# A change to a kernel

A Trainium2 kernel in Tile for eight cores. Each change is traced through the code before it is run; then its result is given, and at the end why.

## The inputs

From the reference program:

~~~python
kernel_name = 'mk_hybrid_d1_jaxref_r8_95f911'
~~~

The reference program's inputs, by name, type and shape, before any split over the cores:

~~~text
L0_attn_a_x: bfloat16 [2, 1024, 128]
L0_attn_a_W_kv_down: bfloat16 [128, 128]
L0_attn_a_W_k_up: bfloat16 [128, 128]
L0_attn_a_W_v_up: bfloat16 [128, 128]
L0_attn_a_W_q: bfloat16 [128, 128]
L0_attn_a_W_q_rope: bfloat16 [128, 32]
L0_attn_a_W_k_rope: bfloat16 [128, 32]
L0_attn_a_W_o: bfloat16 [128, 128]
L0_attn_b_qkv_weights: bfloat16 [128, 384]
L0_ffn_router_w: bfloat16 [8, 128]
L0_ffn_w1: bfloat16 [8, 128, 512]
L0_ffn_b1: bfloat16 [8, 512]
L0_ffn_w2: bfloat16 [8, 512, 128]
L0_ffn_b2: bfloat16 [8, 128]
~~~

## The kernel

This version passes the check below.

~~~python
import numpy as np
import ml_dtypes
from concourse import mybir
import concourse.bass as bass
BF = mybir.dt.bfloat16
F32 = mybir.dt.float32
AF = mybir.ActivationFunctionType
ALU = mybir.AluOpType
AX = mybir.AxisListType
EPS = 1e-5
CAP = 257
GROUPS = [list(range(8))]
def input_shard_spec():
    return {"L0_attn_a_x": ("core_a", None, None)}
def _bf(a):
    return np.ascontiguousarray(np.asarray(a, dtype=np.float32).astype(ml_dtypes.bfloat16))
def _constants():
    p = np.arange(128)
    ident = np.eye(128)
    s2 = np.zeros((128, 128))
    for a in range(2):
        for b in range(2):
            for r in range(32):
                s2[64 + 32 * a + r, 64 + 32 * b + r] = 1
    mid = np.eye(128) - 1.0 / 128
    blk = (p[:, None] // 64 == p[None, :] // 64) * 1.0
    hma = np.where(p[:, None] < 64, (p[:, None] // 8 == np.arange(8)[None, :]), 1.0)
    hmb = (p[:, None] % 16 == np.arange(16)[None, :]) * 1.0
    cst = np.concatenate([ident, s2, mid, blk, hma, hmb], axis=1)
    inv = 1.0 / 10000.0 ** (np.arange(0, 32, 2, dtype=np.float32) / 32)
    inv = inv.astype(np.float32)
    f = np.concatenate([inv, inv])
    def table(t, head):
        ang = (t.astype(np.float32)[None, :] * f[:, None]).astype(np.float32)
        return np.concatenate([np.full((64, len(t)), head), np.cos(ang), np.sin(ang)], axis=0)
    kt = table(np.arange(1024), 1.0)
    m = np.arange(256)
    per_core, causal = [], []
    for c in range(4):
        t = 128 * (m // 32) + 4 * (m % 32) + c
        causal.append(np.concatenate([(np.arange(1024)[None, :] <= t[128 * a:128 * a + 128][:, None]) * 1.0 for a in range(2)], axis=1))
        mask = (p[:, None] <= 4 * np.arange(32)[None, :] + c) * 1.0
        pick = (p[:, None] < 16) * (p[:, None] % 8 == 2 * c + p[None, :] // 64) * 1.0
        own = (p[:, None] == 4 * np.arange(32)[None, :] + c) * 1.0
        per_core.append(np.concatenate([table(t, 0.0), mask, pick, own], axis=1))
    j = p % 64
    q = 1.0 / 64
    cf = np.stack([j * q, j * q**2 - q, -q + 0 * j, j * q**3 - q**2, -q**2 + 0 * j,
                   (p < 64) * q**3, (p >= 64) * q**3, (p == 0) * 1.0, (p == 64) * 1.0,
                   np.full(128, EPS), np.full(128, -0.5)] + [np.full(128, -0.5)] * 5, axis=1)
    return _bf(cst), _bf(kt), _bf(np.stack(per_core)), _bf(np.stack(causal)), np.ascontiguousarray(cf.astype(np.float32))
def kernel(tc, ins, outs):
    nc = tc.nc
    x = ins["L0_attn_a_x"]
    out = outs[0]
    cst_np, kt_np, pc_np, ca_np, cf_np = _constants()
    cst_d = nc.inline_tensor(cst_np, name="cst")
    kt_d = nc.inline_tensor(kt_np, name="ktab")
    pc_d = nc.inline_tensor(pc_np, name="percore")
    ca_d = nc.inline_tensor(ca_np, name="causal")
    cf_d = nc.inline_tensor(cf_np, name="cf")
    pid = nc.partition_id()
    c = pid % 4
    r0 = (pid // 4) * 4
    with tc.sbuf_pool(name="sb", bufs=1) as sb, \
            tc.sbuf_pool(name="wk", bufs=2) as wk, \
            tc.psum_pool(name="big", bufs=6) as big, \
            tc.psum_pool(name="sm", bufs=2) as sm, \
            tc.manual_schedule():
        def t(shape, dt, name):
            return sb.tile(shape, dt, name=name)
        def w(shape, dt, name, bufs=2):
            return wk.tile(shape, dt, name=name, bufs=bufs)
        def ps(shape, dt=F32):
            return sm.tile(shape, dt, name="ps")
        def psbig(shape, dt=F32):
            return big.tile(shape, dt, name="pb")
        early = [True]
        def ph(shape, dt=F32):
            return psbig(shape, dt) if early[0] else ps(shape, dt)
        V, A, P, PE = nc.vector, nc.scalar, nc.gpsimd, nc.tensor
        xb = t([128, 8, 128], BF, "xb")
        xv = x[0].rearrange("(a p) d -> p a d", p=128)
        cst = t([128, 536], BF, "cst_s")
        wd = t([128, 128], BF, "wd")
        fr = t([128, 320], BF, "fr")
        wq = t([128, 160], BF, "wq")
        kt = t([128, 1024], BF, "kt")
        pc = t([128, 448], BF, "pc")
        cf = t([128, 16], F32, "cf")
        nc.sync.dma_start(out=xb[:, 0:4, :], in_=xv[:, 0:4, :])
        A.dma_start(out=wd[:], in_=ins["L0_attn_a_W_kv_down"][:, :])
        A.dma_start(out=cst[:], in_=cst_d[:, :])
        zer = t([128, 512], BF, "zer")
        V.memset(zer[:], 0.0)
        epst = t([128, 1], F32, "epst")
        V.memset(epst[:], EPS)
        dum = t([128, 1], F32, "dum")
        P.dma_start(out=wq[:, 0:128], in_=ins["L0_attn_a_W_q"][:, :])
        P.dma_start(out=wq[:, 128:160], in_=ins["L0_attn_a_W_q_rope"][:, :])
        A.dma_start(out=fr[:, 0:128], in_=ins["L0_attn_a_W_k_up"][:, :])
        A.activation(out=dum[:], in_=epst[:], func=AF.Sqrt)
        A.dma_start(out=fr[:, 128:160], in_=ins["L0_attn_a_W_k_rope"][:, :])
        A.dma_start(out=fr[:, 192:320], in_=ins["L0_attn_a_W_v_up"][:, :])
        nc.sync.dma_start(out=xb[:, 4:8, :], in_=xv[:, 4:8, :])
        nc.sync.dma_start(out=pc[:], in_=pc_d[bass.ds(c, 1), :, :].rearrange("o p f -> p (o f)"))
        nc.sync.dma_start(out=kt[:, 0:512], in_=kt_d[:, 0:512])
        nc.sync.dma_start(out=kt[:, 512:1024], in_=kt_d[:, 512:1024])
        nc.sync.dma_start(out=cf[:], in_=cf_d[:, :])
        wo = t([128, 128], BF, "wo")
        nc.sync.dma_start(out=wo[:], in_=ins["L0_attn_a_W_o"][:, :])
        rw = t([8, 128], BF, "rw")
        nc.sync.dma_start(out=rw[:], in_=ins["L0_ffn_router_w"][:, :])
        w1 = t([128, 8, 512], BF, "w1")
        w1b = t([127, 8, 512], BF, "w1b")
        w1d = ins["L0_ffn_w1"]
        nc.sync.dma_start(out=w1[0:127, :, :], in_=w1d[:, 0:127, :].rearrange("e d h -> d e h"))
        nc.sync.dma_start(out=w1[127:128, :, :], in_=ins["L0_ffn_b1"][:, :].unsqueeze(0))
        nc.sync.dma_start(out=w1b[:], in_=w1d[:, 127:128, :].rearrange("e o h -> o e h").broadcast_to([127, 8, 512]))
        wqkv = t([128, 384], BF, "wqkv")
        nc.sync.dma_start(out=wqkv[:], in_=ins["L0_attn_b_qkv_weights"][:, :])
        tril = t([128, 2, 1024], BF, "tril")
        nc.sync.dma_start(out=tril[:], in_=ca_d[bass.ds(c, 1), :, :].rearrange("o p (a f) -> p (o a) f", a=2))
        w2 = t([128, 8, 4, 128], BF, "w2")
        nc.sync.dma_start(out=w2[:], in_=ins["L0_ffn_w2"][:, :, :].rearrange("e (k p) d -> p e k d", k=4))
        b2 = t([1, 8, 128], BF, "b2")
        nc.sync.dma_start(out=b2[:], in_=ins["L0_ffn_b2"][:, :].unsqueeze(0))
        ident, s2, mid, blk = (cst[:, 128 * i:128 * i + 128] for i in range(4))
        hmas, hmbs = cst[:, 512:520], cst[:, 520:536]
        mask, pick, own = pc[:, 256:288], pc[0:16, 288:416], pc[:, 416:448]
        wqa = t([128, 2, 128], BF, "wqa")
        wqr = t([128, 128], BF, "wqr")
        P.memset(wqa[:], 0.0)
        P.memset(wqr[:], 0.0)
        va = t([128, 8, 16, 9], BF, "va")
        P.memset(va[:, :, :, 8:9], 1.0)
        hma = t([128, 8, 128], BF, "hma")
        hmb = t([128, 16, 128], BF, "hmb")
        ones = t([128, 128], BF, "ones")
        identf = t([128, 128], F32, "identf")
        onesf = t([128, 128], F32, "onesf")
        pt = [t([128, 4, 16, 128], BF, "pt0"), t([128, 8, 16, 128], BF, "pt1")]
        zf = [t([128, 128], BF, f"zf{i}") for i in range(2)]
        nh = t([128, 4], F32, "nh")
        V.memset(nh[:], -0.5)
        def rstd(mv, n, name):
            ve = w([128, n], F32, "ve" + name)
            V.tensor_scalar_add(ve[:], mv[:, :, 1], EPS)
            r = w([128, n], F32, "rs" + name)
            P.tensor_tensor(r[:], ve[:], nh[:, 0:n], ALU.pow)
            return r
        def stats(srcs, name):
            n = len(srcs)
            st = w([128, n, 6], F32, "st" + name)
            mv = w([128, n, 2], F32, "mv" + name)
            for a, s in enumerate(srcs):
                V.bn_stats(st[:, a, :], s)
            for a in range(n):
                V.bn_aggr(mv[:, a, :], st[:, a, :])
            return mv
        warm = psbig([128, 512])
        def fill(n, dst=None):
            for _ in range(n):
                PE.matmul((warm if dst is None else dst)[:], lhsT=zer[:, 0:128], rhs=zer[:], start=True, stop=True)
        fill(6)
        tp = ps([128, 128], BF)
        PE.transpose(tp[:], wd[:], ident)
        wdT = t([128, 128], BF, "wdT")
        A.copy(wdT[:], tp[:])
        P.tensor_copy(wqr[:, 64:96], wq[:, 128:160])
        P.tensor_copy(wqr[:, 112:128], wq[:, 128:144])
        P.tensor_copy(wqa[:, :, 0:64], wq[:, 0:128].rearrange("p (g f) -> p g f", g=2))
        P.tensor_copy(hma[:], hmas.unsqueeze(2).broadcast_to([128, 8, 128]))
        V.tensor_scalar_mul(wqr[:, 96:112], wq[:, 144:160], -1.0)
        mv0 = stats([xb[:, a, :] for a in range(4)], "x0")
        sd = w([128, 4], F32, "sd")
        A.activation(out=sd[:], in_=mv0[:, :, 1], func=AF.Sqrt, bias=epst[:])
        r0_ = w([128, 4], F32, "r0_")
        V.reciprocal(r0_[:], sd[:])
        P.tensor_scalar_mul(fr[:, 160:176], fr[:, 144:160], -1.0)
        P.tensor_copy(fr[:, 176:192], fr[:, 128:144])
        A.activation(out=dum[:], in_=sd[:, 0:1], func=AF.Exp)
        fill(5)
        fp = ps([128, 320])
        PE.matmul(fp[:], lhsT=wdT[:], rhs=fr[:], start=True, stop=True)
        wka = t([128, 2, 128], BF, "wka")
        wva = t([128, 128], BF, "wva")
        A.copy(wka[:, :, 0:64], fp[:, 0:128].rearrange("p (g f) -> p g f", g=2))
        A.copy(wka[:, :, 64:128], fp[:, 128:192].unsqueeze(1).broadcast_to([128, 2, 64]))
        A.copy(wva[:], fp[:, 192:320])
        ztA = t([128, 1024], BF, "ztA")
        ka = t([128, 2, 1024], BF, "ka")
        zo = t([128, 2, 128], BF, "zo")
        qa = [t([128, 2, 8, 128], BF, f"qa{i}") for i in range(2)]
        zz = [t([128, 4, 128], BF, f"zz{q}") for q in range(2)]
        def z_norm(q, mv, r, a, eng):
            eng.tensor_scalar(zz[q][:, a, :], xb[:, 4 * q + a, :], mv[:, a, 0:1], r[:, a:a + 1], ALU.subtract, ALU.mult)
        def own_z(hf, eng_copy):
            tz = ph([128, 128])
            for i in range(4):
                PE.matmul(tz[:, 32 * i:32 * i + 32], lhsT=zz[hf][:, i, :], rhs=own, start=(i == 0), stop=(i == 3), skip_group_check=True)
            eng_copy(zo[:, hf, :], tz[:])
        def q_proj(hf):
            qp = ps([128, 128])
            PE.matmul(qp[:], lhsT=wqr[:], rhs=zo[:, hf, :], start=True, stop=True)
            pr = w([128, 128], BF, "pr")
            V.tensor_mul(pr[:], qp[:], pc[:, 128 * hf:128 * hf + 128])
            return pr
        def q_sum(hf, pr, eng_copy):
            qp2 = ps([128, 2, 128])
            for g in range(2):
                PE.matmul(qp2[:, g, :], lhsT=wqa[:, g, :], rhs=zo[:, hf, :], start=(g == 0), stop=False, skip_group_check=True)
            for g in range(2):
                PE.matmul(qp2[:, g, :], lhsT=s2, rhs=pr[:], start=False, stop=True, skip_group_check=True)
            qb = w([128, 2, 128], BF, "qb")
            eng_copy(qb[:], qp2[:])
            return qb
        def q_expand(hf, qb, u, g=None):
            for gg in (range(2) if g is None else (g,)):
                V.tensor_mul(qa[hf][:, gg, :, 64 * u:64 * u + 64], qb[:, gg, 64 * u:64 * u + 64].unsqueeze(1).broadcast_to([128, 8, 64]), hma[:, :, 0:64])
        def k_first():
            kp = ph([128, 2, 128])
            for g in range(2):
                PE.matmul(kp[:, g, :], lhsT=wka[:, g, :], rhs=ztA[:, 0:128], start=True, stop=True)
            V.tensor_mul(ka[:, :, 0:128], kp[:], kt[:, 0:128].unsqueeze(1).broadcast_to([128, 2, 128]))
        def k_rest(g):
            kp = ph([128, 384])
            PE.matmul(kp[:], lhsT=wka[:, g, :], rhs=ztA[:, 128:512], start=True, stop=True)
            V.tensor_mul(ka[:, g, 128:512], kp[:], kt[:, 128:512])
        def z_trans(q, eng_copy):
            tz = ps([128, 4, 128], BF)
            for a in range(4):
                PE.transpose(tz[:, a, :], zz[q][:, a, :], ident)
            eng_copy(ztA[:, 512 * q:512 * q + 512], tz[:].rearrange("p a f -> p (a f)"))
        def k_proj(q, g):
            kp = ph([128, 512])
            PE.matmul(kp[:], lhsT=wka[:, g, :], rhs=ztA[:, 512 * q:512 * q + 512], start=True, stop=True)
            V.tensor_mul(ka[:, g, 512 * q:512 * q + 512], kp[:], kt[:, 512 * q:512 * q + 512])
        def v_proj(q, eng_copy):
            vp = ph([128, 4, 128])
            for a in range(4):
                J = 4 * q + a
                PE.matmul(vp[:, a, :], lhsT=ztA[:, 128 * J:128 * J + 128], rhs=wva[:], start=True, stop=True)
            eng_copy(va[:, 4 * q:4 * q + 4, :, 0:8], vp[:].rearrange("p a (h f) -> p a h f", h=16))
        def drain(*gens):
            live = list(gens)
            while live:
                live = [g for g in live if next(g, StopIteration) is not StopIteration]
        fill(3)
        for a in range(4):
            z_norm(0, mv0, r0_, a, V)
        z_trans(0, A.copy)
        own_z(0, A.copy)
        mv1 = stats([xb[:, 4 + a, :] for a in range(4)], "x1")
        r1_ = rstd(mv1, 4, "x")
        fill(1)
        pr = q_proj(0)
        fill(1)
        qb = q_sum(0, pr, A.copy)
        fill(1)
        k_first()
        fill(3)
        q_expand(0, qb, 0)
        q_expand(0, qb, 1)
        for a in range(4):
            z_norm(1, mv1, r1_, a, V)
        k_rest(0)
        def pool_fills():
            for J, n in ((1, 32), (2, 64), (3, 96)):
                P.memset(pt[0][:, J, :, 0:n], 0.0)
            P.memset(ones[:], 1.0)
            P.memset(onesf[:], 1.0)
            for J, n in ((1, 32), (2, 64), (3, 96)):
                P.memset(pt[1][:, J + 4, :, 0:n], 0.0)
            for i in range(2):
                P.memset(zf[i][:, 127:128], 1.0)
        pool_fills()
        wqb = t([128, 128], BF, "wqb")
        wkb = t([128, 8, 2, 32], BF, "wkb")
        def pool_late():
            P.tensor_copy(identf[:], ident)
            P.tensor_copy(hmb[:], hmbs.unsqueeze(2).broadcast_to([128, 16, 128]))
            P.tensor_copy(wqb[:].rearrange("d (b h) -> d b h", b=8), wqkv[:, 0:128].rearrange("d (h b) -> d b h", b=8))
            P.memset(wkb[:], 0.0)
            for par in range(2):
                P.tensor_copy(wkb[:, :, par, 16 * par:16 * par + 16], wqkv[:, 128:256].rearrange("d (h j) -> d j h", j=8))
        early[0] = False
        class Attn:
            def __init__(self, k_lhsT, q_rhs, scale, pre=None):
                self.k, self.q, self.scale, self.pre = k_lhsT, q_rhs, scale, pre
                self.units = []
                for hf in range(2):
                    b = 4 * hf
                    tri = [("p", b, 0), ("p", b, 2), ("p", b + 1, 2), ("s", b + 1, b + 3), ("p", b + 2, 2)]
                    full = [("p", J, il) for J in range(b) for il in (0, 2)]
                    done = [[], [b], [], [b + 1], [b + 2, b + 3]] + [[J] if il else [] for _, J, il in full]
                    for (kind, J, o), d in zip(tri + full, done):
                        if kind == "p":
                            msk = [(J, o)] if J == b + o else []
                            self.units.append((hf, ("p", J, o, 0), [], []))
                            self.units.append((hf, ("p", J, o, 1), msk, d))
                        else:
                            self.units.append((hf, ("s", J, J - b, 0), [(J, J - b)], []))
                            self.units.append((hf, ("s", o, o - b, 0), [(o, o - b)], d))
                self.acc = [None, None]
                self.bank = [None, None]
                self.n = [0, 0]
            def front(self, idx):
                hf, (kind, J, o, g), _, _ = self.units[idx]
                P_ = pt[hf]
                if kind == "p":
                    s = psbig([128, 8, 64])
                    PE.matmul(s[:], lhsT=self.k(g, J), rhs=self.q(hf, g, 32 * o, 64), start=True, stop=True)
                    A.activation(out=P_[:, J, 8 * g:8 * g + 8, 32 * o:32 * o + 64], in_=s[:], func=AF.Exp, scale=self.scale)
                else:
                    s = psbig([128, 16, 32])
                    for g in range(2):
                        PE.matmul(s[:, 8 * g:8 * g + 8, :], lhsT=self.k(g, J), rhs=self.q(hf, g, 32 * o, 32), start=True, stop=True)
                    A.activation(out=P_[:, J, :, 32 * o:32 * o + 32], in_=s[:], func=AF.Exp, scale=self.scale)
            def domask(self, idx):
                hf, _, msk, _ = self.units[idx]
                for JJ, il in msk:
                    sl = pt[hf][:, JJ, :, 32 * il:32 * il + 32]
                    V.tensor_mul(sl, sl, mask.unsqueeze(1).broadcast_to([128, 16, 32]))
            def back(self, idx):
                hf, _, _, dn = self.units[idx]
                nJ = 4 if hf == 0 else 8
                for J in dn:
                    if self.acc[hf] is None:
                        self.bank[hf] = ph([128, 512])
                        self.acc[hf] = self.bank[hf][:, 0:144].rearrange("p (h f) -> p h f", h=16)
                    acc = self.acc[hf]
                    first = self.n[hf] == 0
                    self.n[hf] += 1
                    for h in range(16):
                        PE.matmul(acc[:, h, :], lhsT=pt[hf][:, J, h, :], rhs=va[:, J, h, :], start=(first and h == 0), stop=(self.n[hf] == nJ), skip_group_check=True)
                return self.n[hf] == nJ and dn
            def run(self, sides, post):
                N = len(self.units)
                self.av = 0
                for idx in range(N):
                    self.front(idx)
                    if idx > 1:
                        self.domask(idx - 2)
                    if idx % 2:
                        sides[:] = [g for g in sides if next(g, StopIteration) is not StopIteration]
                    lag = 6 if idx < 20 else 4 if idx < 28 else 3
                    while self.av <= idx - lag:
                        if self.back(self.av):
                            sides.append(post(0))
                        self.av += 1
                drain(*sides)
        rT = t([128, 8], BF, "rT")
        rawT = t([128, 128], BF, "rawT")
        xr = [t([128, 128], F32, f"xr{i}") for i in range(2)]
        x2 = [t([128, 128], F32, f"x2{i}") for i in range(2)]
        def router_weights():
            tpr = ps([128, 8], BF)
            PE.transpose(tpr[:], rw[:], ident[0:8, 0:8])
            rT0 = t([128, 8], BF, "rT0")
            V.tensor_copy(rT0[:], tpr[:])
            yield
            rp2 = ps([128, 8])
            PE.matmul(rp2[:], lhsT=mid, rhs=rT0[:], start=True, stop=True)
            V.tensor_scalar_mul(rT[:], rp2[:], 0.5)
            yield
        def w1_prep():
            for e in range(8):
                V.tensor_sub(w1[0:127, e], w1[0:127, e], w1b[:, e])
                yield
        base_e = t([128, 1], F32, "base_e")
        V.memset(base_e[:], float(np.e))
        fl = t([1, 4], mybir.dt.int32, "fl")
        GE = (mybir.EngineType.PE, mybir.EngineType.DVE, mybir.EngineType.Pool, mybir.EngineType.SP, mybir.EngineType.Activation)
        def guard_start(rec):
            ok = w([128, 16], F32, "ok")
            V.tensor_scalar(ok[:], rec[:], 1e-25, None, ALU.is_ge)
            okb = w([128, 16], BF, "okb")
            V.scalar_tensor_tensor(okb[:], rec[:], 1e15, ok[:], ALU.is_le, ALU.mult)
            return okb
        def guard_count(okb):
            cn = ps([128, 16])
            PE.matmul(cn[:], lhsT=ones[:], rhs=okb[:], start=True, stop=True)
            return cn
        def guard_end(cn, slot):
            cs = w([1, 1], F32, "cs")
            V.tensor_reduce(cs[:], cn[0:1, :], axis=AX.X, op=ALU.add)
            V.tensor_scalar(fl[0:1, slot:slot + 1], cs[:], 2047.5, None, ALU.is_lt)
        def guarded(slot, body):
            flag = nc.values_load(fl[0:1, slot:slot + 1], engines=GE, min_val=0, max_val=1, skip_runtime_bounds_check_because="a comparison's 0 or 1")
            with tc.If(flag > 0, preferred_fallthrough_block=False):
                body()
        fb_s = t([128, 1024], F32, "fb_s")
        fb_n = t([128, 1024], F32, "fb_n")
        fb_p = t([128, 1024], BF, "fb_p")
        fb_t = t([128, 8, 128], BF, "fb_t")
        fb_m = t([128, 4], F32, "fb_m")
        def safe_attention(bank, hf, q_of, k_of, nheads, v_of, ob_of, scale, neg):
            n = 4 + 4 * hf
            L = 128 * n
            with tc.For_i(0, nheads, iteration_sync="staggered") as h:
                for u in range(n // 4):
                    cols = slice(512 * u, 512 * u + 512)
                    PE.matmul(bank[:], lhsT=q_of(h), rhs=k_of(cols), start=True, stop=True)
                    V.scalar_tensor_tensor(fb_s[:, cols], bank[:], scale, tril[:, hf, cols], ALU.mult, ALU.mult)
                    V.tensor_scalar(fb_n[:, cols], tril[:, hf, cols], neg, -neg, ALU.mult, ALU.add)
                    V.tensor_add(fb_s[:, cols], fb_s[:, cols], fb_n[:, cols])
                V.tensor_reduce(fb_m[:, 0:1], fb_s[:, 0:L], axis=AX.X, op=ALU.max)
                V.tensor_scalar(fb_s[:, 0:L], fb_s[:, 0:L], fb_m[:, 0:1], -200.0, ALU.subtract, ALU.max)
                P.tensor_tensor(fb_n[:, 0:L], base_e[:].broadcast_to([128, L]), fb_s[:, 0:L], ALU.pow)
                V.tensor_copy(fb_p[:, 0:L], fb_n[:, 0:L])
                V.tensor_reduce(fb_m[:, 1:2], fb_p[:, 0:L], axis=AX.X, op=ALU.add)
                V.reciprocal(fb_m[:, 2:3], fb_m[:, 1:2])
                for u in range(n // 4):
                    for J in range(4):
                        PE.matmul(bank[:, 128 * J:128 * J + 128], lhsT=fb_p[:, 128 * (4 * u + J):128 * (4 * u + J) + 128], rhs=ident, start=True, stop=True)
                    V.tensor_copy(fb_t[:, 4 * u:4 * u + 4], bank[:].rearrange("p (j q) -> p j q", j=4))
                for J in range(n):
                    PE.matmul(bank[:, 0:8], lhsT=fb_t[:, J, :], rhs=v_of(J, h), start=(J == 0), stop=(J == n - 1))
                V.tensor_scalar_mul(ob_of(h), bank[:, 0:8], fb_m[:, 2:3])
        def mm_(shape):
            return ps(shape)[:]
        class Moe:
            def __init__(self, tag):
                self.tag = tag
                self.zT = [t([128, 128], BF, f"zT{tag}{i}") for i in range(2)]
                self.hl = [t([128, 16], BF, f"hl{tag}{i}") for i in range(2)]
                self.sc = t([128, 2, 8], F32, "sc" + tag)
                self.mv = t([128, 1, 2], F32, "mv" + tag)
                self.r = t([128, 1], F32, "r" + tag)
                self.SCT = [t([16, 8, 128], BF, f"SCT{tag}{i}") for i in range(2)]
                self.s0 = t([128, 512], F32, "s0" + tag)
                self.y = [None, None]
                self.bc = [None, None]
            def norm(self, hf, src, sfx=""):
                st = w([128, 6], F32, "stm" + sfx)
                V.bn_stats(st[:], src[:])
                V.bn_aggr(self.mv[:, 0, :], st[:])
                ve = w([128, 1], F32, "vem" + sfx)
                V.tensor_scalar_add(ve[:], self.mv[:, :, 1], EPS)
                P.tensor_tensor(self.r[:], ve[:], nh[:, 0:1], ALU.pow)
            def chain(self, hf, src, mm, slot=None, rec=None, sfx=""):
                mv, r = self.mv, self.r
                lp = mm([128, 8])
                PE.matmul(lp, lhsT=rawT[:], rhs=rT[:], start=True, stop=True)
                nm = w([128, 1], F32, "nm" + sfx)
                V.tensor_reduce(nm[:], lp, axis=AX.X, op=ALU.max, negate=True)
                nr = w([128, 1], F32, "nr" + sfx)
                V.tensor_mul(nr[:], nm[:], r[:])
                th = w([128, 8], F32, "th" + sfx)
                A.activation(out=th[:], in_=lp, func=AF.Tanh, bias=nr[:], scale=r[:, 0:1])
                V.tensor_scalar(zf[hf][:, 0:127], src[:, 0:127], mv[:, 0, 0:1], r[:, 0:1], ALU.subtract, ALU.mult)
                if slot is not None:
                    okb = guard_start(rec)
                yield
                if hf == 0:
                    yield
                if slot is not None:
                    cn = guard_count(okb)
                V.tensor_scalar(th[:], th[:], -1.0, 1.0, ALU.mult, ALU.add)
                V.reciprocal(th[:], th[:])
                ex = w([128, 8], F32, "ex" + sfx)
                sm_ = w([128, 1], F32, "sm_" + sfx)
                e2 = w([128, 8], F32, "e2" + sfx)
                V.tensor_scalar(e2[:], th[:], 2.0, -8.0, ALU.mult, ALU.add, accum_out=sm_[:])
                V.tensor_scalar(ex[:], th[:], 2.0, -1.0, ALU.mult, ALU.add)
                V.reciprocal(sm_[:], sm_[:])
                hl = self.hl[hf]
                V.tensor_scalar_mul(hl[:, 0:8], ex[:], sm_[:, 0:1])
                V.scalar_tensor_tensor(hl[:, 8:16], ex[:], sm_[:, 0:1], hl[:, 0:8], ALU.mult, ALU.subtract)
                if slot is not None:
                    guard_end(cn, slot)
            def operand(self, hf, mm):
                tz = mm([128, 128])
                PE.matmul(tz, lhsT=zf[hf][:], rhs=ident, start=True, stop=True, skip_group_check=True)
                V.tensor_copy(self.zT[hf][:], tz)
            def send(self, hf):
                hl = self.hl[hf]
                tl = ps([16, 128], BF)
                PE.transpose(tl[:], hl[:], ident)
                hT = w([16, 128], BF, "hT")
                V.tensor_copy(hT[:], tl[:])
                with tc.collective(replica_groups=GROUPS, shared_outs=[self.SCT[hf][:]], sems=1) as cc:
                    inc = cc.remote_dma_broadcast_einops(self.SCT[hf][:], hT[:], remote_sem=cc.sems[0], repeat="R p f -> S p R f")
                    cc.wait_inc(cc.sems[0], inc, acquire=[self.SCT[hf][:]])
                V.tensor_add(self.sc[:, hf, :], hl[:, 0:8], hl[:, 8:16])
            def spread(self, hf):
                bc = ps([128, 4, 128])
                PE.matmul(bc[:], lhsT=pick, rhs=self.SCT[hf][:, bass.ds(r0, 4), :], start=True, stop=True)
                if hf == 0:
                    V.tensor_copy(self.s0[:], bc[:].rearrange("p a f -> p (a f)"))
                self.bc[hf] = bc
            def search(self):
                q = 1.0 / 64
                junk = w([128, 512], BF, "junk")
                junka = w([128, 512], BF, "junka")
                cand = cf[:, 0:1]
                lo = late = None
                for rnd in range(3):
                    cd = w([128, 1], F32, "cd")
                    ca = w([128, 1], F32, "ca")
                    V.tensor_scalar(junk[:], self.s0[:], cand, None, ALU.is_ge, ALU.add, accum_out=cd[:])
                    A.activation(out=junka[:], in_=self.bc[1][:].rearrange("p a f -> p (a f)"), func=AF.Sign, scale=-1.0, bias=cand, accum_out=ca[:])
                    if late is not None:
                        late()
                    yield
                    ind = w([128, 1], BF if rnd < 2 else F32, f"ind{rnd // 2}")
                    V.scalar_tensor_tensor(ind[:], cd[:], 2.0, ca[:], ALU.mult, ALU.is_gt)
                    nn = ps([128, 2])
                    if rnd < 2:
                        PE.matmul(nn[:, 0:1], lhsT=blk, rhs=ind[:], start=True, stop=True)
                        base, dec = (cf[:, 1:2], cf[:, 2:3]) if rnd == 0 else (None, None)
                        cn = w([128, 1], F32, "cn")
                        if rnd == 0:
                            V.tensor_scalar(cn[:], nn[:, 0:1], q, cf[:, 1:2], ALU.mult, ALU.add)
                            lo = w([128, 2], F32, "lo1")
                            rl = w([128, 2], F32, "rl")
                            V.tensor_scalar(lo[:, 0:1], nn[:, 0:1], q, cf[:, 2:3], ALU.mult, ALU.add)
                            def late():
                                V.tensor_add(lo[:, 1:2], lo[:, 0:1], cf[:, 3:4])
                                V.tensor_scalar_mul(rl[:], cf[:, 7:9], lo[:, 0:1])
                        else:
                            V.tensor_scalar(cn[:], nn[:, 0:1], q * q, lo[:, 1:2], ALU.mult, ALU.add)
                            lo2 = w([128, 1], F32, "lo2")
                            V.tensor_scalar(lo2[:], nn[:, 0:1], q * q, -q * q - q ** 3, ALU.mult, ALU.add)
                            lp2 = w([128, 2], F32, "lp2")
                            def late():
                                V.scalar_tensor_tensor(lp2[:], cf[:, 7:9], lo2[:, 0:1], rl[:], ALU.mult, ALU.add)
                        cand = cn[:, 0:1]
                        yield
                    else:
                        m2 = w([128, 2], BF, "m2")
                        PE.matmul(nn[:], lhsT=onesf[:], rhs=lp2[:], start=True, stop=False)
                        V.tensor_scalar_mul(m2[:], cf[:, 5:7], ind[:, 0:1])
                        PE.matmul(nn[:], lhsT=ones[:], rhs=m2[:], start=False, stop=True)
                        tr = w([128, 2], F32, "tr")
                        V.tensor_copy(tr[:], nn[:])
                        yield
                TH = w([128, 8, 2], F32, "TH")
                with tc.collective(replica_groups=GROUPS, shared_outs=[TH[:]], sems=1) as cc:
                    inc = cc.remote_dma_broadcast_einops(TH[:], tr[:], remote_sem=cc.sems[0], repeat="R p f -> S p R f")
                    cc.wait_inc(cc.sems[0], inc, acquire=[TH[:]])
                self.gate = w([128, 2, 8], F32, "gate")
                thv = TH[:, bass.ds(r0, 4), :].rearrange("p r e -> p (r e)")
                V.tensor_tensor(self.gate[:], self.sc[:], thv.unsqueeze(1).broadcast_to([128, 2, 8]), ALU.is_ge)
                V.tensor_mul(self.gate[:], self.gate[:], self.sc[:])
                yield
            def ffn(self, hf):
                gs = {}
                self.y[hf] = [None, None]
                def first(e):
                    h = psbig([128, 4, 128])
                    for k in range(4):
                        PE.matmul(h[:, k, :], lhsT=w1[:, e, 128 * k:128 * k + 128], rhs=self.zT[hf][:], start=True, stop=True)
                    gs[e] = w([128, 4, 128], BF, "g", bufs=4)
                    A.activation(out=gs[e][:], in_=h[:], func=AF.Gelu)
                def second(e):
                    q = e // 4
                    if self.y[hf][q] is None:
                        self.y[hf][q] = psbig([128, 4, 128])
                        PE.matmul(self.y[hf][q][:], lhsT=ones[0:1, :], rhs=b2[:, 4 * q:4 * q + 4, :], start=True, stop=False, skip_group_check=True)
                    for k in range(4):
                        PE.matmul(self.y[hf][q][:, e % 4, :], lhsT=gs[e][:, k, :], rhs=w2[:, e, k, :], start=False, stop=(e % 4 == 3 and k == 3), skip_group_check=True)
                for e in range(8):
                    first(e)
                    if e > 1:
                        second(e - 2)
                    if e:
                        yield
                second(6)
                yield
                second(7)
                yield
            def residual(self):
                self.sum = [ps([128, 128]) for _ in range(2)]
                for hf in range(2):
                    PE.matmul(self.sum[hf][:], lhsT=identf[:], rhs=xr[hf][:], start=True, stop=False)
            def scale(self, hf, split):
                tm = w([128, 4, 128], BF, "tma")
                for e in range(split, 8):
                    A.activation(out=tm[:, e - 4, :], in_=self.y[hf][1][:, e - 4, :], func=AF.Copy, scale=self.gate[:, hf, e:e + 1])
                return tm
            def combine(self, hf, tma, split):
                tm = w([128, 5, 128], BF, "tm")
                V.tensor_mul(tm[:, 0:4, :], self.y[hf][0][:], self.gate[:, hf, 0:4].unsqueeze(2).broadcast_to([128, 4, 128]))
                for e in range(4, split):
                    V.tensor_scalar_mul(tm[:, e, :], self.y[hf][1][:, e - 4, :], self.gate[:, hf, e:e + 1])
                rows = [tm[:, e, :] for e in range(split)] + [tma[:, e - 4, :] for e in range(split, 8)]
                for n, row in enumerate(rows):
                    PE.matmul(self.sum[hf][:], lhsT=ident, rhs=row, start=False, stop=(n == 7))
        def layer(att, sides, normalize, fall, tag, fillers, spot):
            moe = Moe(tag)
            base = 0 if tag == "a" else 2
            def post(hf):
                rec = w([128, 16], F32, "rec")
                V.reciprocal(rec[:], att.acc[hf][:, :, 8])
                if hf == 0:
                    yield from normalize(hf, att.acc[hf], rec, moe, base)
                    yield
                    moe.operand(0, mm_)
                    return
                for k, _ in enumerate(normalize(hf, att.acc[hf], rec, moe, None)):
                    if k == 0:
                        cn = guard_count(guard_start(rec))
                    if k == 1:
                        guard_end(cn, base + 1)
                    if k == spot:
                        moe.spread(0)
                        guarded(base + 1, redo)
                    yield
            def redo(hf=1):
                bank = psbig([128, 512])
                fall(hf, bank)
                moe.norm(hf, xr[hf], "f")
                if hf == 0:
                    drain(moe.chain(hf, xr[hf], lambda shape: bank[:, 256:256 + shape[1]], sfx="f"))
                    moe.operand(0, lambda shape: bank[:, 256:256 + shape[1]])
            att.run(sides, post)
            A.activation(out=dum[:], in_=epst[:], func=AF.Gelu)
            guarded(base, lambda: redo(0))
            for idx in range(len(att.units) - 2, len(att.units)):
                att.domask(idx)
            f0 = moe.ffn(0)
            next(f0)
            for k in range(att.av, len(att.units)):
                for _ in range(6):
                    PE.matmul(att.bank[1][:, 0:144], lhsT=zer[:, 0:128], rhs=zer[:, 0:144], start=False, stop=False, skip_group_check=True)
                att.back(k)
            p1 = post(1)
            f1 = moe.ffn(1)
            ff = [f0, f1]
            def more():
                for f in ff:
                    if next(f, StopIteration) is not StopIteration:
                        return
            for k, n in enumerate(fillers):
                next(p1, None)
                if k == 0:
                    moe.send(0)
                for _ in range(n):
                    more()
            drain(p1)
            moe.send(1)
            moe.operand(1, mm_)
            for _ in range(3):
                more()
            moe.spread(1)
            se = moe.search()
            for _ in range(3):
                next(se)
                more()
                next(se)
                more()
            drain(f0, f1)
            A.activation(out=dum[:], in_=epst[:], func=AF.Exp)
            drain(se)
            return moe
        SCA = 1.0 / float(np.sqrt(40.0))
        attA = Attn(lambda g, J: ka[:, g, 128 * J:128 * J + 128], lambda hf, g, lo_, n: qa[hf][:, g, :, lo_:lo_ + n], SCA)
        obs = [t([128, 16, 8], BF, f"ob{i}") for i in range(2)]
        oTs = [t([128, 128], BF, f"oT{i}") for i in range(2)]
        def project(hf, x1, part=(0, 1)):
            for i in range(4 if 0 in part else 0):
                PE.matmul(x1[32 * i:32 * i + 32, 0:128], lhsT=own, rhs=xb[:, 4 * hf + i, :], start=True, stop=False, skip_group_check=True)
            if 1 not in part:
                return
            PE.matmul(x1[:, 0:128], lhsT=oTs[hf][:], rhs=wo[:], start=False, stop=True, skip_group_check=True)
            for i in range(4):
                PE.matmul(x1[:, 128 + 32 * i:160 + 32 * i], lhsT=xb[:, 4 * hf + i, :], rhs=own, start=(i == 0), stop=False, skip_group_check=True)
            PE.matmul(x1[:, 128:256], lhsT=wo[:], rhs=oTs[hf][:], start=False, stop=True, skip_group_check=True)
            V.tensor_copy(xr[hf][:], x1[:, 0:128])
        def normA(hf, acc, rec, moe, slot):
            V.tensor_mul(obs[hf][:], acc[:, :, 0:8], rec[:].unsqueeze(2).broadcast_to([128, 16, 8]))
            yield
            to = ps([128, 128], BF)
            PE.transpose(to[:], obs[hf][:].rearrange("p h f -> p (h f)"), ident)
            V.tensor_copy(oTs[hf][:], to[:])
            yield
            x1 = ps([128, 256])
            project(hf, x1[:])
            moe.norm(hf, xr[hf])
            V.tensor_copy(rawT[:], x1[:, 128:256])
            yield
            yield from moe.chain(hf, xr[hf], mm_, slot, rec)
        def fallA(hf, bank):
            for g in range(2):
                safe_attention(
                    bank, hf, lambda h: qa[hf][:, g, bass.ds(h, 1), :].rearrange("p o q -> p (o q)"),
                    lambda cols: ka[:, g, cols], 8,
                    lambda J, h: va[:, J, bass.ds(h + 8 * g, 1), 0:8].rearrange("p o f -> p (o f)"),
                    lambda h: obs[hf][:, bass.ds(h + 8 * g, 1), :].rearrange("p o f -> p (o f)"), SCA, 1e30)
            PE.matmul(bank[:, 0:128], lhsT=obs[hf][:].rearrange("p h f -> p (h f)"), rhs=ident, start=True, stop=True)
            V.tensor_copy(oTs[hf][:], bank[:, 0:128])
            project(hf, bank)
            V.tensor_copy(rawT[:], bank[:, 128:256])
        def startup_rest():
            k_rest(1)
            v_proj(0, A.copy)
            z_trans(1, A.copy)
            own_z(1, V.tensor_copy)
            yield
            pr1 = q_proj(1)
            k_proj(1, 0)
            yield
            qb1 = q_sum(1, pr1, V.tensor_copy)
            k_proj(1, 1)
            yield
            q_expand(1, qb1, 0)
            v_proj(1, A.copy)
            yield
            q_expand(1, qb1, 1)
            yield
            pool_late()
            yield from router_weights()
            yield from w1_prep()
        moeA = layer(attA, [startup_rest()], normA, fallA, "a", (1, 1, 1, 1, 2), 2)
        qB = [t([128, 16, 128], BF, f"qB{i}") for i in range(2)]
        zB = t([128, 1024], BF, "zB")
        zbt = [t([128, 128], BF, f"zbt{i}") for i in range(2)]
        zall = [t([128, 8, 128], BF, f"zall{i}") for i in range(2)]
        def to_b():
            moeA.residual()
            wt = psbig([128, 512])
            fill(6, wt)
            splits = (4, 4)
            tma = [moeA.scale(hf, splits[hf]) for hf in range(2)]
            for hf in range(2):
                moeA.combine(hf, tma[hf], splits[hf])
            fill(3, wt)
            sm2, r, mv = moeA.sum, [None, None], [None, None]
            for hf in range(2):
                mv[hf] = stats([sm2[hf][:]], f"b{hf}")
                r[hf] = rstd(mv[hf], 1, f"b{hf}")
                A.copy(x2[hf][:], sm2[hf][:])
            fill(2, wt)
            with tc.collective(replica_groups=GROUPS, shared_outs=[zall[0][:], zall[1][:]], sems=2) as cc:
                inc = []
                for hf in range(2):
                    zb = w([128, 128], BF, "zb")
                    V.tensor_scalar(zb[:], sm2[hf][:], mv[hf][:, 0, 0:1], r[hf][:, 0:1], ALU.subtract, ALU.mult)
                    tz = psbig([128, 128], BF)
                    PE.transpose(tz[:], zb[:], ident)
                    V.tensor_copy(zbt[hf][:], tz[:])
                    inc.append(cc.remote_dma_broadcast_einops(zall[hf][:], zbt[hf][:], remote_sem=cc.sems[hf], repeat="R p f -> S p R f"))
                for hf in range(2):
                    cc.wait_inc(cc.sems[hf], inc[hf], acquire=[zall[hf][:]])
            q_b(0)
            fill(6, wt)
        def q_b(hf):
            qp = ps([128, 128])
            PE.matmul(qp[:], lhsT=wqb[:], rhs=zbt[hf][:], start=True, stop=True)
            qb = w([128, 128], BF, "qbB")
            A.copy(qb[:], qp[:])
            V.tensor_mul(qB[hf][:], qb[:].unsqueeze(1).broadcast_to([128, 16, 128]), hmb[:])
        to_b()
        zsel = t([128, 4, 256], BF, "zsel")
        kB = t([128, 8, 128], BF, "kB")
        kp0 = ps([128, 128])
        for hf in range(2):
            V.tensor_copy(zsel[:, :, 128 * hf:128 * hf + 128], zall[hf][:, bass.ds(r0, 4), :])
            zv = zsel[:, :, 128 * hf:128 * hf + 128].rearrange("d c (j u) -> d c u j", u=2)
            for b in range(8):
                PE.matmul(kp0[32 * (b // 2):32 * (b // 2) + 32, 64 * hf:64 * hf + 64], lhsT=wkb[:, 0, b % 2, :], rhs=zv[:, b % 4, b // 4, :], start=(b % 2 == 0), stop=(b % 2 == 1), skip_group_check=True)
        A.copy(kB[:, 0, :], kp0[:])
        zBv = zB[:].rearrange("d (m c) -> d c m", c=4)
        for hf in range(2):
            P.tensor_copy(zBv[:, :, 128 * hf:128 * hf + 128], zsel[:, :, 128 * hf:128 * hf + 128])
        zh = zsel[:].rearrange("d c (j u) -> d c u j", u=2)
        def k_b(J, eng_copy):
            kp = ps([128, 128])
            for b in range(8):
                PE.matmul(kp[32 * (b // 2):32 * (b // 2) + 32, :], lhsT=wkb[:, J, b % 2, :], rhs=zh[:, b % 4, b // 4, :], start=(b % 2 == 0), stop=(b % 2 == 1), skip_group_check=True)
            eng_copy(kB[:, J, :], kp[:])
        def v_b(q, eng_copy):
            vp = ps([128, 4, 128])
            for a in range(4):
                J = 4 * q + a
                PE.matmul(vp[:, a, :], lhsT=zB[:, 128 * J:128 * J + 128], rhs=wqkv[:, 256:384], start=True, stop=True)
            eng_copy(va[:, 4 * q:4 * q + 4, :, 0:8], vp[:].rearrange("p a (h f) -> p a h f", h=16))
        def rest_b():
            k_b(1, V.tensor_copy)
            yield
            v_b(0, V.tensor_copy)
            yield
            k_b(2, V.tensor_copy)
            k_b(3, V.tensor_copy)
            yield
            q_b1()
            k_b(4, V.tensor_copy)
            yield
            k_b(5, V.tensor_copy)
            k_b(6, V.tensor_copy)
            yield
            k_b(7, V.tensor_copy)
            v_b(1, V.tensor_copy)
            yield
        def q_b1():
            qp = ps([128, 128])
            PE.matmul(qp[:], lhsT=wqb[:], rhs=zbt[1][:], start=True, stop=True)
            qb = w([128, 128], BF, "qbB")
            V.tensor_copy(qb[:], qp[:])
            V.tensor_mul(qB[1][:], qb[:].unsqueeze(1).broadcast_to([128, 16, 128]), hmb[:])
        SCB = 1.0 / float(np.sqrt(8.0))
        attB = Attn(lambda g, J: kB[:, J, :], lambda hf, g, lo_, n: qB[hf][:, 8 * g:8 * g + 8, lo_:lo_ + n], SCB)
        ofs = [t([128, 16, 8], F32, f"of{i}") for i in range(2)]
        def add(hf):
            ofv = ofs[hf][:].rearrange("p h f -> p (h f)")
            x3b = w([128, 128], BF, "x3b")
            V.tensor_add(x3b[:], x2[hf][:], ofv)
            V.tensor_add(xr[hf][:], x2[hf][:], ofv)
            return x3b
        def normB(hf, acc, rec, moe, slot):
            V.tensor_mul(ofs[hf][:], acc[:, :, 0:8], rec[:].unsqueeze(2).broadcast_to([128, 16, 8]))
            x3b = add(hf)
            yield
            tz = ps([128, 128], BF)
            PE.transpose(tz[:], x3b[:], ident)
            moe.norm(hf, xr[hf])
            V.tensor_copy(rawT[:], tz[:])
            yield
            yield from moe.chain(hf, xr[hf], mm_, slot, rec)
        def fallB(hf, bank):
            safe_attention(
                bank, hf, lambda h: qB[hf][:, bass.ds(h, 1), :].rearrange("p o q -> p (o q)"),
                lambda cols: kB[:].rearrange("p j f -> p (j f)")[:, cols], 16,
                lambda J, h: va[:, J, bass.ds(h, 1), 0:8].rearrange("p o f -> p (o f)"),
                lambda h: ofs[hf][:, bass.ds(h, 1), :].rearrange("p o f -> p (o f)"), SCB, 1e9)
            PE.matmul(bank[:, 0:128], lhsT=add(hf)[:], rhs=ident, start=True, stop=True)
            V.tensor_copy(rawT[:], bank[:, 0:128])
        moeB = layer(attB, [rest_b()], normB, fallB, "b", (1, 1, 1, 2), 1)
        fo = [t([128, 128], BF, f"fo{i}") for i in range(2)]
        fin = [t([128, 8, 128], BF, f"fin{i}") for i in range(2)]
        moeB.residual()
        splits = (4, 4)
        tma = [moeB.scale(hf, splits[hf]) for hf in range(2)]
        for hf in range(2):
            moeB.combine(hf, tma[hf], splits[hf])
        with tc.collective(replica_groups=GROUPS, shared_outs=[fin[0][:], fin[1][:]], sems=2) as cc:
            inc = []
            for hf in range(2):
                V.tensor_copy(fo[hf][:], moeB.sum[hf][:])
                inc.append(cc.remote_dma_broadcast_einops(fin[hf][:], fo[hf][:], remote_sem=cc.sems[hf], repeat="R p f -> S p R f"))
            for hf in range(2):
                cc.wait_inc(cc.sems[hf], inc[hf], acquire=[fin[hf][:]])
        for hf in range(2):
            for b in range(2):
                dst = out[b, 512 * hf:512 * hf + 512, :].rearrange("(p c) d -> p c d", c=4)
                (nc.sync, nc.scalar)[b].dma_start(out=dst, in_=fin[hf][:, 4 * b:4 * b + 4, :])
~~~

## The check

Each version is built for the chip and then run in the instruction-level simulator with its race detector on. The run must end, and the outputs must be finite and agree with the reference within bounds. A version can fail by a data race, a semaphore race, a deadlock, NaN or inf, wrong values, a read of memory that it has not written, or a refusal by the build. The simulator fills memory that was never written with NaN and refuses most reads of bytes that still belong to an earlier tile. Tile gives a tile its slot at its first write; tiles of one tag take their slots in the order in which the code first writes them, while other ready work may be reordered; a deadlock over slots is found when the kernel is built.

## Change 1, to the kernel above

~~~diff
--- before.py
+++ after.py
@@ -616,15 +616,13 @@
                     drain(moe.chain(hf, xr[hf], lambda shape: bank[:, 256:256 + shape[1]], sfx="f"))
                     moe.operand(0, lambda shape: bank[:, 256:256 + shape[1]])
             att.run(sides, post)
+            guarded(base, lambda: redo(0))
             A.activation(out=dum[:], in_=epst[:], func=AF.Gelu)
-            guarded(base, lambda: redo(0))
             for idx in range(len(att.units) - 2, len(att.units)):
                 att.domask(idx)
             f0 = moe.ffn(0)
             next(f0)
             for k in range(att.av, len(att.units)):
-                for _ in range(6):
-                    PE.matmul(att.bank[1][:, 0:144], lhsT=zer[:, 0:128], rhs=zer[:, 0:144], start=False, stop=False, skip_group_check=True)
                 att.back(k)
             p1 = post(1)
             f1 = moe.ffn(1)
@@ -713,7 +711,7 @@
             pool_late()
             yield from router_weights()
             yield from w1_prep()
-        moeA = layer(attA, [startup_rest()], normA, fallA, "a", (1, 1, 1, 1, 2), 2)
+        moeA = layer(attA, [startup_rest()], normA, fallA, "a", (1, 1, 3, 2, 2), 2)
         qB = [t([128, 16, 128], BF, f"qB{i}") for i in range(2)]
         zB = t([128, 1024], BF, "zB")
         zbt = [t([128, 128], BF, f"zbt{i}") for i in range(2)]
@@ -827,7 +825,7 @@
                 lambda h: ofs[hf][:, bass.ds(h, 1), :].rearrange("p o f -> p (o f)"), SCB, 1e9)
             PE.matmul(bank[:, 0:128], lhsT=add(hf)[:], rhs=ident, start=True, stop=True)
             V.tensor_copy(rawT[:], bank[:, 0:128])
-        moeB = layer(attB, [rest_b()], normB, fallB, "b", (1, 1, 1, 2), 1)
+        moeB = layer(attB, [rest_b()], normB, fallB, "b", (2, 2, 2, 2), 1)
         fo = [t([128, 128], BF, f"fo{i}") for i in range(2)]
         fin = [t([128, 8, 128], BF, f"fin{i}") for i in range(2)]
         moeB.residual()
~~~

### Trace

1. The diff, hunk by hunk.
   - Hunk 1a moves `guarded(base, lambda: redo(0))` ahead of the `dum` Gelu. It touches flag `fl[base]`, the `dum` tile and a "pb" bank inside the If.
   - Hunk 1b removes six zero matmuls per trip into `att.bank[1][:, 0:144]`.
   - Hunk 2 changes layer A's fillers from (1,1,1,1,2) to (1,1,3,2,2). It touches the trip count of `more()`, hence `h`, `y`, `g` and `zT`.
   - Hunk 3 changes layer B's fillers from (1,1,1,2) to (2,2,2,2), touching the same objects under tag "b".

2. Moved guard. `dum` is written by activations and read by nothing printed. `redo(0)` writes `xr[0]`, `rawT`, `zf[0]`, `hl[0]` and `zT[0]`, and the Gelu of `epst` shares none of them. `next(f0)`, which reads `zT[0]`, still follows the guard. The move closes.

3. Removed matmuls. Does the accumulator depend on them? There are 10 units for hf 0 and 26 for hf 1, so N = 36. At idx 35 the lag is 3, so `run` has backed units through 32 and `att.av` is 33. The first J of hf 1, with `start=(first and h == 0)`, is already issued and covers all 16 heads. The removed matmuls used `start=False` with a zero operand, so they added 0.0 to columns whose bits were set. The Trainium skill's PSUM page says a matmul without the first flag adds where the bit is set, so the sum is unchanged. No wait went with them that `back` needs: its own reads of `pt` and `va` carry the dependencies. Closed.

4. Count the yields of `ffn`. The loop has `if e: yield`, so e = 0 does not yield and e = 1..7 give seven; then `second(6)` and `second(7)` give one each. Total: nine. `next(f0)` before the fillers takes yield 1, having run `first(0)` and `first(1)`. Eight yields remain.

5. `more()` walks `ff = [f0, f1]` and returns after the first generator that does not stop. Calls 1 to 8 take f0's yields 2 to 9. Call 9 finds f0 exhausted, gets the `StopIteration` default, and goes on to f1 in the same call.

6. Layer A's old list sums to 6, so the fillers left f0 at yield 7. The later three calls, after `moe.operand(1, mm_)`, took yields 8 and 9 and then started f1. The new list by k: k=0 makes call 1; k=1 call 2; k=2 calls 3, 4, 5; k=3 calls 6, 7; k=4 calls 8, 9. Call 9 therefore falls inside the filler loop.

7. What does call 9 run? f1 is `moe.ffn(1)`: `first(0)` and `first(1)` issue `PE.matmul(h[:, k, :], lhsT=w1[...], rhs=self.zT[hf][:], ...)` with hf = 1. Who has written `zT[1]` of tag "a"? The only writer is `operand`: `V.tensor_copy(self.zT[hf][:], tz)`. For hf 1 it is called at `moe.operand(1, mm_)`, after the filler loop, `drain(p1)` and `moe.send(1)`.

8. Could another path write it earlier? `post` calls `operand(0, mm_)` only for hf 0. `redo` calls `operand(0, ...)` only under `hf == 0`. `chain` writes `zf[hf]`, not `zT`. `Moe.__init__` only creates the tile, with no memset. Tag "a" is the first layer, with its own name `zTa1` in a bufs=1 pool. So at call 9 the tile has had no write and no slot, and eight matmuls read it.

9. Could reordering save it? The kernel traces the read before the write, so the dependency recorded is write-after-read: the later copy waits for the matmuls, never the reverse.

10. Layer B: 2+2+2+2 = 8 calls, which reach f0's yield 9 exactly. f1 begins only with the first call after `operand(1)`. At `spot` 1 two calls have run instead of one; f0 holds `y[0][0]` and transient `h` banks, which the Gelu frees, so `redo` can obtain one of six "pb" banks. `spread(0)` still follows `send(0)` at k = 0. Layer B closes.

11. Slots in A: f0 keeps two `y` banks and `h` uses others of the six; "g" holds at most about three of four. No shortage precedes call 9.

12. Weighing: layer A's ninth filler call reads `zTa1` before any write, on every schedule and every core. The forecast is a failure for a read of memory never written.

Verdict before the run: it reads memory that it has not written, or goes out of bounds (chance of passing: 3 in 100).

### Result

The version read memory that it had not written, or went out of bounds.

~~~text
concourse.bass_interp.WorkerFailure: Worker process crashed during simulation: 1 (exit code 1), 2 (exit code 1), 3 (exit code 1), 4 (exit code 1), 5 (exit code 1), 6 (exit code 1), 7 (exit code 1), 8 (exit code 1)
Worker 1 raised RuntimeError: Attempt to read data for sbuf tensor zTa1_324 (id: 78) accessed memory that's uninitialized
(The other workers' errors are in this exception's `raised`, and on stderr.)
~~~

## Trying a fix

Steps 6 to 8 found it: the message's `zTa1` is `zT[1]` of tag "a", read on all eight workers by the ninth `more()` of layer A's fillers. A repair must leave at most eight calls before `moe.operand(1, mm_)`; trimming the last count keeps the rest of the change.

~~~diff
--- before.py
+++ after.py
@@ -712,5 +712,5 @@
             yield from router_weights()
             yield from w1_prep()
-        moeA = layer(attA, [startup_rest()], normA, fallA, "a", (1, 1, 3, 2, 2), 2)
+        moeA = layer(attA, [startup_rest()], normA, fallA, "a", (1, 1, 3, 2, 1), 2)
         qB = [t([128, 16, 128], BF, f"qB{i}") for i in range(2)]
         zB = t([128, 1024], BF, "zB")
~~~

The counts now sum to eight, which with `next(f0)` reach exactly the nine yields of `f0`; `f1` starts after `moe.operand(1, mm_)` has written `zTa1`. Layer B has the same total and needs no edit. The remaining risk is a second fault hidden behind the first, in the moved guard or in the order of "pb" banks. At layer A's inner redo `f0` holds one or two `y` banks of six, so a shortage is unlikely. Chance of passing: 93 in 100.

The patched version passed the check.

The run confirms that eight filler calls in layer A clear the read; the patched version was not run on a chip. The patch cures the fault and gives up one filler call before `drain(p1)`. Layer B's list was not run alone; its total of eight leaves no spare call either.

## Why change 1 failed

The deciding rule, that a matmul's read of a tile needs a write of that tile traced before it, comes from the code and the message. Before the change the fillers summed to 6, and that margin kept f1 behind `moe.operand(1, mm_)`. A chip would be harmed (not run): experts 0 and 1 of half 1 would multiply whatever bytes the tile held, since the code puts the copy after those reads.

The trace in hindsight. The forecast of the trace was right. Steps 4 to 8 decided it, and recounted, each holds. The message settles the tile for worker 1; step 12's "every core" rests on the code, whose order of these calls is the same on every core. The patched version keeps the moved guard and still lacks the zero matmuls, which supports steps 2 and 3 in the simulator. It also keeps layer B's list unedited, so step 10's closing agrees with the passing run, though no run tested that list alone.

To carry over. When filler counts that advance several generators in turn are raised, count the first generator's remaining yields, and check that the next generator's operands are written before the call that spills over into it.
